# Sharing the one-hot construction between two engines, splitting the first table loads, and re-planning the buffers and the TensorE program around them

A Trainium2 kernel in raw Bass, reviewed for correctness before it was run.

## The reference

~~~python
import numpy as np
import jax
import jax.numpy as jnp
def _softmax(x, axis=-1):
    return jax.nn.softmax(x, axis=axis)
def _gelu(x):
    return jax.nn.gelu(x, approximate=True)
def _silu(x):
    return jax.nn.silu(x)
def _sigmoid(x):
    return jax.nn.sigmoid(x)
def _layernorm(x, axis=-1, eps=1e-05):
    m = jnp.mean(x, axis=axis, keepdims=True)
    v = jnp.var(x, axis=axis, keepdims=True)
    return (x - m) / jnp.sqrt(v + eps)
def _scatter_add(tgt, idx, src, axis=0):
    return tgt.at[idx].add(src)
def _segment_sum(src, seg, n):
    return jax.ops.segment_sum(src, seg, n)
kernel_name = 'mk_dlrm_tower_d1_rec_r8_9914cb'
def setup_inputs(seed: int=0):
    np.random.seed(seed)
    _w = jnp.asarray
    def _rec_inputs():
        import jax
        import jax.numpy as jnp
        _tk = jax.random.key(seed)
        ids = jnp.stack([jax.random.randint(jax.random.fold_in(_tk, 200 + f), (512,), 0, v, jnp.int32) for f, v in enumerate([1250, 12500, 1250, 1000, 1250, 1250, 125000, 12500, 1250, 1000, 1000, 1250, 1000, 12500, 12500, 12500, 12500, 1250, 12500, 12500, 1250, 1250, 1000, 1250, 1250, 1000])], axis=1)
        tbl_0 = 0.05 * jax.random.normal(jax.random.fold_in(_tk, 500 + 0), (1250, 128), jnp.float32)
        tbl_1 = 0.05 * jax.random.normal(jax.random.fold_in(_tk, 500 + 1), (12500, 128), jnp.float32)
        tbl_2 = 0.05 * jax.random.normal(jax.random.fold_in(_tk, 500 + 2), (1250, 128), jnp.float32)
        tbl_3 = 0.05 * jax.random.normal(jax.random.fold_in(_tk, 500 + 3), (1000, 128), jnp.float32)
        tbl_4 = 0.05 * jax.random.normal(jax.random.fold_in(_tk, 500 + 4), (1250, 128), jnp.float32)
        tbl_5 = 0.05 * jax.random.normal(jax.random.fold_in(_tk, 500 + 5), (1250, 128), jnp.float32)
        tbl_6 = 0.05 * jax.random.normal(jax.random.fold_in(_tk, 500 + 6), (125000, 128), jnp.float32)
        tbl_7 = 0.05 * jax.random.normal(jax.random.fold_in(_tk, 500 + 7), (12500, 128), jnp.float32)
        tbl_8 = 0.05 * jax.random.normal(jax.random.fold_in(_tk, 500 + 8), (1250, 128), jnp.float32)
        tbl_9 = 0.05 * jax.random.normal(jax.random.fold_in(_tk, 500 + 9), (1000, 128), jnp.float32)
        tbl_10 = 0.05 * jax.random.normal(jax.random.fold_in(_tk, 500 + 10), (1000, 128), jnp.float32)
        tbl_11 = 0.05 * jax.random.normal(jax.random.fold_in(_tk, 500 + 11), (1250, 128), jnp.float32)
        tbl_12 = 0.05 * jax.random.normal(jax.random.fold_in(_tk, 500 + 12), (1000, 128), jnp.float32)
        tbl_13 = 0.05 * jax.random.normal(jax.random.fold_in(_tk, 500 + 13), (12500, 128), jnp.float32)
        tbl_14 = 0.05 * jax.random.normal(jax.random.fold_in(_tk, 500 + 14), (12500, 128), jnp.float32)
        tbl_15 = 0.05 * jax.random.normal(jax.random.fold_in(_tk, 500 + 15), (12500, 128), jnp.float32)
        tbl_16 = 0.05 * jax.random.normal(jax.random.fold_in(_tk, 500 + 16), (12500, 128), jnp.float32)
        tbl_17 = 0.05 * jax.random.normal(jax.random.fold_in(_tk, 500 + 17), (1250, 128), jnp.float32)
        tbl_18 = 0.05 * jax.random.normal(jax.random.fold_in(_tk, 500 + 18), (12500, 128), jnp.float32)
        tbl_19 = 0.05 * jax.random.normal(jax.random.fold_in(_tk, 500 + 19), (12500, 128), jnp.float32)
        tbl_20 = 0.05 * jax.random.normal(jax.random.fold_in(_tk, 500 + 20), (1250, 128), jnp.float32)
        tbl_21 = 0.05 * jax.random.normal(jax.random.fold_in(_tk, 500 + 21), (1250, 128), jnp.float32)
        tbl_22 = 0.05 * jax.random.normal(jax.random.fold_in(_tk, 500 + 22), (1000, 128), jnp.float32)
        tbl_23 = 0.05 * jax.random.normal(jax.random.fold_in(_tk, 500 + 23), (1250, 128), jnp.float32)
        tbl_24 = 0.05 * jax.random.normal(jax.random.fold_in(_tk, 500 + 24), (1250, 128), jnp.float32)
        tbl_25 = 0.05 * jax.random.normal(jax.random.fold_in(_tk, 500 + 25), (1000, 128), jnp.float32)
        _rk = jax.random.fold_in(_tk, 7)
        r_dense_x = -0.000514642 + 1.00011 * jax.random.normal(jax.random.fold_in(_rk, 101), (512, 128), jnp.float32)
        W_top1 = 0.0456912 * jax.random.normal(jax.random.fold_in(_tk, 801), (479, 512), jnp.float32)
        W_top2 = 0.0441942 * jax.random.normal(jax.random.fold_in(_tk, 802), (512, 256), jnp.float32)
        W_top3 = 0.0625 * jax.random.normal(jax.random.fold_in(_tk, 803), (256, 1), jnp.float32)
        b_top1 = jnp.zeros((512,), jnp.float32)
        b_top2 = jnp.zeros((256,), jnp.float32)
        return (r_dense_x, ids, tbl_0, tbl_1, tbl_2, tbl_3, tbl_4, tbl_5, tbl_6, tbl_7, tbl_8, tbl_9, tbl_10, tbl_11, tbl_12, tbl_13, tbl_14, tbl_15, tbl_16, tbl_17, tbl_18, tbl_19, tbl_20, tbl_21, tbl_22, tbl_23, tbl_24, tbl_25, W_top1, b_top1, W_top2, b_top2, W_top3)
    r_dense_x, ids, tbl_0, tbl_1, tbl_2, tbl_3, tbl_4, tbl_5, tbl_6, tbl_7, tbl_8, tbl_9, tbl_10, tbl_11, tbl_12, tbl_13, tbl_14, tbl_15, tbl_16, tbl_17, tbl_18, tbl_19, tbl_20, tbl_21, tbl_22, tbl_23, tbl_24, tbl_25, W_top1, b_top1, W_top2, b_top2, W_top3 = _rec_inputs()
    def _L0_rec_setup():
        import jax, jax.numpy as jnp
        import numpy as np
        F = 26
        D = 128
        B = 2048
        _TRIU_I, _TRIU_J = np.triu_indices(F + 1, k=1)
        _TRIU_I = jnp.asarray(_TRIU_I)
        _TRIU_J = jnp.asarray(_TRIU_J)
        key = jax.random.key(seed)
        k1, k2 = jax.random.split(key)
        sparse_x = jax.random.normal(k1, (B, F, D), dtype=jnp.float32)
        dense_x = jax.random.normal(k2, (B, D), dtype=jnp.float32)
        return {'sparse_x': sparse_x, 'dense_x': dense_x}
    _L0_rec_all = _L0_rec_setup()
    _L0_rec_in = {k: v for k, v in _L0_rec_all.items() if k in ()}
    del _L0_rec_all
    return {'r_dense_x': r_dense_x, 'ids': ids, 'tbl_0': tbl_0, 'tbl_1': tbl_1, 'tbl_2': tbl_2, 'tbl_3': tbl_3, 'tbl_4': tbl_4, 'tbl_5': tbl_5, 'tbl_6': tbl_6, 'tbl_7': tbl_7, 'tbl_8': tbl_8, 'tbl_9': tbl_9, 'tbl_10': tbl_10, 'tbl_11': tbl_11, 'tbl_12': tbl_12, 'tbl_13': tbl_13, 'tbl_14': tbl_14, 'tbl_15': tbl_15, 'tbl_16': tbl_16, 'tbl_17': tbl_17, 'tbl_18': tbl_18, 'tbl_19': tbl_19, 'tbl_20': tbl_20, 'tbl_21': tbl_21, 'tbl_22': tbl_22, 'tbl_23': tbl_23, 'tbl_24': tbl_24, 'tbl_25': tbl_25, 'W_top1': W_top1, 'b_top1': b_top1, 'W_top2': W_top2, 'b_top2': b_top2, 'W_top3': W_top3}
def reference(r_dense_x, ids, tbl_0, tbl_1, tbl_2, tbl_3, tbl_4, tbl_5, tbl_6, tbl_7, tbl_8, tbl_9, tbl_10, tbl_11, tbl_12, tbl_13, tbl_14, tbl_15, tbl_16, tbl_17, tbl_18, tbl_19, tbl_20, tbl_21, tbl_22, tbl_23, tbl_24, tbl_25, W_top1, b_top1, W_top2, b_top2, W_top3):
    import jax
    import jax.numpy as jnp
    def _L0_rec_ref(sparse_x, dense_x):
        import jax, jax.numpy as jnp
        import numpy as np
        F = 26
        D = 128
        B = 2048
        _TRIU_I, _TRIU_J = np.triu_indices(F + 1, k=1)
        _TRIU_I = jnp.asarray(_TRIU_I)
        _TRIU_J = jnp.asarray(_TRIU_J)
        combined = jnp.concatenate([sparse_x, dense_x[:, None, :]], axis=1)
        interact = jnp.einsum('bfd,bgd->bfg', combined, combined)
        return interact[:, _TRIU_I, _TRIU_J]
    e = jnp.stack([tbl_0[ids[:, 0]], tbl_1[ids[:, 1]], tbl_2[ids[:, 2]], tbl_3[ids[:, 3]], tbl_4[ids[:, 4]], tbl_5[ids[:, 5]], tbl_6[ids[:, 6]], tbl_7[ids[:, 7]], tbl_8[ids[:, 8]], tbl_9[ids[:, 9]], tbl_10[ids[:, 10]], tbl_11[ids[:, 11]], tbl_12[ids[:, 12]], tbl_13[ids[:, 13]], tbl_14[ids[:, 14]], tbl_15[ids[:, 15]], tbl_16[ids[:, 16]], tbl_17[ids[:, 17]], tbl_18[ids[:, 18]], tbl_19[ids[:, 19]], tbl_20[ids[:, 20]], tbl_21[ids[:, 21]], tbl_22[ids[:, 22]], tbl_23[ids[:, 23]], tbl_24[ids[:, 24]], tbl_25[ids[:, 25]]], axis=1)
    z = _L0_rec_ref(e, r_dense_x)
    z = z.reshape(z.shape[0], -1)
    h = jnp.concatenate([z, r_dense_x], axis=1)
    h = jnp.maximum(h @ W_top1 + b_top1, 0.0)
    h = jnp.maximum(h @ W_top2 + b_top2, 0.0)
    y = h @ W_top3
    return y
_drawn_inputs = setup_inputs
def setup_inputs(seed=0):
    import zlib
    import numpy as np
    out = dict(_drawn_inputs(seed))
    spreads = {'b_top1': (0.0, 0.1), 'b_top2': (0.0, 0.1)}
    factors = {}
    for name, (base, spread) in spreads.items():
        noise = np.random.default_rng([zlib.crc32(name.encode()), seed]).standard_normal(out[name].shape)
        drawn = base * np.exp(spread * noise) if base else spread * noise
        out[name] = jnp.asarray(drawn.astype(out[name].dtype))
    for name, factor in factors.items():
        out[name] = (out[name] * factor).astype(out[name].dtype)
    return out
~~~

## The kernel before

This version passed the check below.

~~~python
from contextlib import ExitStack
import concourse.bass as bass
from concourse import mybir
F32 = mybir.dt.float32
F32R = mybir.dt.float32r
I32 = mybir.dt.int32
ALU = mybir.AluOpType
ACT = mybir.ActivationFunctionType
P = 128
TILES = 4
BATCH = TILES * P
FIELDS = 26
SLOTS = FIELDS + 1
D = 128
VOCAB = [1250, 12500, 1250, 1000, 1250, 1250, 125000, 12500, 1250, 1000, 1000, 1250, 1000,
         12500, 12500, 12500, 12500, 1250, 12500, 12500, 1250, 1250, 1000, 1250, 1250, 1000]
LOOK_FIELDS = [3, 9, 10, 12, 22, 25, 0, 2, 4, 5]
GATHER_FIELDS = [f for f in range(FIELDS) if f not in LOOK_FIELDS]
NL = len(LOOK_FIELDS)
NG = len(GATHER_FIELDS)
DENSE = NL
SLOT_FIELDS = LOOK_FIELDS + [FIELDS] + GATHER_FIELDS
CHUNKS = [-(-VOCAB[f] // P) for f in LOOK_FIELDS]
MAX_CHUNKS = max(CHUNKS)
CHUNK_KINDS = sorted(set(CHUNKS))
COUPLES = NL // 2
STEPS = [CHUNKS[2 * j] for j in range(COUPLES)]
STEP0 = [sum(STEPS[:j]) for j in range(COUPLES + 1)]
RING = 7
WIDE_HELD = 2
HEAD_STEPS = 4
CODE_SHIFT = 9
assert all(CHUNKS[2 * j] == CHUNKS[2 * j + 1] for j in range(COUPLES))
ARENA = 48
PLACE = [0, 8, 16, 24, 32, 40, 0, 10, 20, 30]
FREED_BY = [None] * 6 + [0, 1, 1, 2]
for _i in range(6, NL):
    _last = max(f for f in range(6) if PLACE[f] < PLACE[_i] + CHUNKS[_i] and PLACE[_i] < PLACE[f] + CHUNKS[f])
    assert FREED_BY[_i] == _last // 2
GROUP = 4
NGROUPS = NG // GROUP
H1 = 512
H2 = 256
N1 = H1 // P
N2 = H2 // P
HALF = N1 // 2
JQ = P // 4
QB = JQ // 2
PACKS = [
    (16, 0, [(1, 0, 11), (0, 1, 16)]),
    (8, 0, [(1, 0, 8), (0, 1, 8)]),
    (4, 0, [(8, 8, 3), (1, 0, 4), (0, 1, 4)]),
    (24, 16, [(1, 0, 3), (0, 1, 8)]),
    (2, 0, [(4, 4, 6), (1, 0, 2), (0, 1, 2)]),
    (1, 0, [(2, 2, 13)]),
    (26, 24, [(0, 1, 2)]),
]
PACK_ENDS = [0, 2, 6]
DOTS = [(16, 11, 1), (4, 12, 3), (1, 3, len(PACKS))]
def pack_order():
    order = []
    for g0, f0, dims in PACKS:
        box = [(f0, g0)]
        for step_g, step_f, count in dims:
            box = [(f + n * step_f, g + n * step_g) for f, g in box for n in range(count)]
        order += box
    return order
PAIRS = SLOTS * (SLOTS - 1) // 2
assert sorted(pack_order()) == [(f, g) for f in range(SLOTS) for g in range(f + 1, SLOTS)]
PAIR_CHUNKS = -(-PAIRS // P)
def pack_count(dims):
    n = 1
    for _, _, count in dims:
        n *= count
    return n
for _c, _end in enumerate(PACK_ENDS):
    assert sum(pack_count(dims) for _, _, dims in PACKS[:_end + 1]) >= min(PAIRS, (_c + 1) * P)
def turn_index(t, g):
    return 1 + t * NGROUPS + g
def build(nc, ids_gather, ids_look, x, tables, looks, w1, b1, w2, b2, w3, out):
    with ExitStack() as ctx:
        def sb(name, shape, dt=F32):
            return ctx.enter_context(nc.sbuf_tensor(name, shape, dt))
        def sem(name):
            return ctx.enter_context(nc.semaphore(name))
        ident = sb("ident", [P, P])
        zeros = sb("zeros", [P, P])
        row_ids = sb("row_ids", [P, len(CHUNK_KINDS), MAX_CHUNKS])
        ids_rows = sb("ids_rows", [P, TILES * NG], I32)
        ids_wide = sb("ids_wide", [P, WIDE_HELD, 2 * BATCH], I32)
        with nc.sbuf_tensor("table", [P, ARENA, D], F32) as table:
            pass
        low = sb("low", [P, ARENA, D], F32R)
        high = sb("high", [P, ARENA, D], F32R)
        onehot = sb("onehot", [P, RING, 2 * BATCH], F32R)
        rows = sb("rows", [P, TILES * NG, D])
        x_rows = sb("x_rows", [P, TILES, D])
        dense = sb("dense", [P, BATCH])
        vecs = sb("vecs", [P, BATCH // 2, SLOTS, 2])
        dots = sb("dots", [P, SLOTS, 32])
        pairs = sb("pairs", [P, PAIR_CHUNKS * P])
        pairs_t = sb("pairs_t", [P, PAIR_CHUNKS, P])
        w1_sb = sb("w1_sb", [P, PAIR_CHUNKS + 1, H1])
        w2_sb = sb("w2_sb", [P, N1, H2])
        w3_sb = sb("w3_sb", [P, N2])
        b1_sb = sb("b1_sb", [P, N1])
        b2_sb = sb("b2_sb", [P, N2])
        h1 = sb("h1", [P, N1, P])
        h2 = sb("h2", [P, N2, P])
        y = sb("y", [1, BATCH])
        turn_ps = ctx.enter_context(nc.psum_tensor("turn_ps", [P, 2, 512], F32))
        gram_ps = ctx.enter_context(nc.psum_tensor("gram_ps", [P, 2, 512], F32))
        look_ps = ctx.enter_context(nc.psum_tensor("look_ps", [P, 4, 512], F32))
        ids_landed = sem("ids_landed")
        wide_landed = [sem(f"wide_landed{j}") for j in range(COUPLES)]
        table_landed = [sem(f"table_landed{i}") for i in range(NL)]
        x_landed, w1_landed, w2_landed, small_landed = sem("x_landed"), sem("w1_landed"), sem("w2_landed"), sem("small_landed")
        rows_landed = [[sem(f"rows_landed{t}_{g}") for g in range(NGROUPS)] for t in range(TILES)]
        blank = sem("blank")
        consts_ready = sem("consts_ready")
        zeros_ready = sem("zeros_ready")
        high_ready = sem("high_ready")
        low_ready = sem("low_ready")
        hot_ready = sem("hot_ready")
        step_used = sem("step_used")
        look_saved = sem("look_saved")
        last_look_saved = sem("last_look_saved")
        turned = sem("turned")
        turn_saved = sem("turn_saved")
        gram_done = sem("gram_done")
        dots_ready = sem("dots_ready")
        pairs_packed = sem("pairs_packed")
        pairs_turned = sem("pairs_turned")
        pairs_saved = [sem("pairs_saved_act"), sem("pairs_saved_dve")]
        h1_done = sem("h1_done")
        h1_saved = [sem("h1_saved_dve"), sem("h1_saved_act")]
        h2_done = sem("h2_done")
        h2_saved = [sem("h2_saved_dve"), sem("h2_saved_act")]
        y_done = sem("y_done")
        y_saved = sem("y_saved")
        out_landed = sem("out_landed")
        def part(arena, i):
            return arena[:, PLACE[i]:PLACE[i] + CHUNKS[i], :]
        def kind(j):
            return CHUNK_KINDS.index(STEPS[j])
        def h1_cols(n):
            return look_ps[:, 2 + n // HALF, (n % HALF) * P:(n % HALF + 1) * P]
        def turned_pairs(c):
            return look_ps[:, 1 - c % 2, (2 + c // 2) * P:(3 + c // 2) * P]
        def tile_vecs(t, slots):
            return vecs[:, t * P // 2:(t + 1) * P // 2, slots, :]
        block = ctx.enter_context(nc.Block())
        @block.sync
        def _(sp):
            def wide_dma(j):
                if j >= WIDE_HELD:
                    sp.wait_ge(hot_ready, STEP0[j - WIDE_HELD + 1])
                sp.dma_start(ids_wide[:, j % WIDE_HELD, :],
                             ids_look[j * 2 * BATCH:(j + 1) * 2 * BATCH].rearrange("(o n) -> o n", o=1)
                             .to_broadcast([P, 2 * BATCH])).then_inc(wide_landed[j], 16)
            def table_dma(i):
                if FREED_BY[i] is not None:
                    sp.wait_ge(step_used, STEP0[FREED_BY[i] + 1])
                sp.dma_start(part(table, i), looks[i].rearrange("(p k) d -> p k d", p=P)
                             ).then_inc(table_landed[i], 16)
            sp.dma_start(ids_rows[:], ids_gather).then_inc(ids_landed, 16)
            wide_dma(0)
            table_dma(0)
            table_dma(1)
            wide_dma(1)
            table_dma(2)
            table_dma(3)
            sp.dma_start(x_rows[:], x.rearrange("(t p) d -> p t d", p=P)).then_inc(x_landed, 16)
            table_dma(4)
            table_dma(5)
            wide_dma(2)
            table_dma(6)
            wide_dma(3)
            table_dma(7)
            table_dma(8)
            wide_dma(4)
            table_dma(9)
            sp.dma_start(w1_sb[:].rearrange("p c n -> p (c n)"), w1).then_inc(w1_landed, 16)
            sp.dma_start(b1_sb[:], b1).then_inc(small_landed, 16)
            sp.dma_start(b2_sb[:], b2).then_inc(small_landed, 16)
            sp.dma_start(w3_sb[:], w3).then_inc(small_landed, 16)
            sp.dma_start(w2_sb[:], w2.rearrange("(n p) m -> p n m", p=P)).then_inc(w2_landed, 16)
            sp.wait_ge(y_saved, TILES)
            sp.dma_start(out.rearrange("b o -> o b"), y[:]).then_inc(out_landed, 16)
            sp.wait_ge(out_landed, 16)
        @block.gpsimd
        def _(pool):
            for n, chunks in enumerate(CHUNK_KINDS):
                nc.gpsimd.iota(row_ids[:, n, 0:chunks], pattern=[[1, chunks]], base=0, channel_multiplier=chunks,
                               allow_small_or_imprecise_dtypes=True).then_inc(consts_ready, 1)
            nc.gpsimd.memset(ident[:], 0.0).then_inc(blank, 1)
            pool.wait_ge(blank, 1)
            nc.gpsimd.affine_select(out=ident[:], in_=ident[:], compare_op=ALU.not_equal, fill=1.0, base=0,
                                    pattern=[[-1, P]], channel_multiplier=1).then_inc(consts_ready, 1)
            pool.wait_ge(ids_landed, 16)
            for t in range(TILES):
                for i in range(NG):
                    nc.gpsimd.indirect_dma_start(
                        rows[:, t * NG + i, :], None, tables[GATHER_FIELDS[i]],
                        bass.IndirectOffsetOnAxis(ap=ids_rows[:, t * NG + i:t * NG + i + 1], axis=0)
                    ).then_inc(rows_landed[t][i // GROUP], 16)
        @block.tensor
        def _(pe):
            part_of_code = ExitStack()
            def go_on(name):
                part_of_code.close()
                part_of_code.enter_context(nc.body(name, valid_engines=[mybir.EngineType.PE]))
            def hop(name):
                pe.br(f"{name}_pad")
                go_on(f"{name}_back")
            def pad(name):
                pe.br(f"{name}_over")
                go_on(f"{name}_pad")
                pe.wait_ge(zeros_ready, 1)
                pe.br(f"{name}_back")
                go_on(f"{name}_over")
            def look_up(j):
                if j >= 2:
                    pe.wait_ge(look_saved, j - 1)
                head = HEAD_STEPS if j == 0 else 1
                order = [(f, name, k) for name in ("high", "low") for f in range(2) for k in range(head)]
                order += [(f, name, k) for k in range(head, STEPS[j]) for f in range(2) for name in ("high", "low")]
                for f, name, k in order:
                    i = 2 * j + f
                    if f == 0 and name == "high":
                        pe.wait_ge(hot_ready, STEP0[j] + k + 1)
                    if k == 0:
                        pe.wait_ge(high_ready if name == "high" else low_ready, i + 1)
                    weights = part(high if name == "high" else low, i)[:, k, :]
                    mm = nc.tensor.matmul(look_ps[:, j % 2 * 2 + f, :], weights,
                                          onehot[:, (STEP0[j] + k) % RING, f * BATCH:(f + 1) * BATCH],
                                          start=(name == "high" and k == 0),
                                          stop=(name == "low" and k == STEPS[j] - 1))
                    if f == 1 and name == "low":
                        mm.then_inc(step_used, 1)
                    if j == COUPLES - 1 and f == 1 and name == "low" and k % 2 == 1 and k < 2 * NGROUPS:
                        turn(0, k // 2)
                    if j == COUPLES - 1 and f == 1 and name == "low" and k == STEPS[j] - 2:
                        hop("tile0")
            def turn_x():
                pe.wait_ge(x_landed, 16)
                for i in range(TILES):
                    mm = nc.tensor.transpose(turn_ps[:, 0, i * P:(i + 1) * P], x_rows[:, i, :], ident[:])
                mm.then_inc(turned, 1)
            def turn(t, g):
                n = turn_index(t, g)
                pe.wait_ge(turn_saved, n - 1)
                pe.wait_ge(rows_landed[t][g], 16 * GROUP)
                for i in range(GROUP):
                    mm = nc.tensor.transpose(turn_ps[:, n % 2, i * P:(i + 1) * P],
                                             rows[:, t * NG + g * GROUP + i, :], ident[:])
                mm.then_inc(turned, 1)
            def gram(t, b, pad_at=None):
                if b == 0:
                    pe.wait_ge(turn_saved, turn_index(t, NGROUPS - 1) + 1)
                    if t > 0:
                        pe.wait_ge(dots_ready, t * len(DOTS))
                for q in range(QB):
                    if q == pad_at:
                        pad(f"gram{t}_{b}")
                    for j in range(4):
                        s = t * P + j * JQ + b * QB + q
                        v = vecs[:, s // 2, :, s % 2]
                        mm = nc.tensor.matmul(gram_ps[32 * j:32 * j + SLOTS, b, q * SLOTS:(q + 1) * SLOTS],
                                              v, v, start=True, stop=True)
                if b == 1:
                    mm.then_inc(gram_done, 1)
            def layer1_dense(t):
                if t > 0:
                    pe.wait_ge(h1_saved[0], t * HALF)
                    pe.wait_ge(h1_saved[1], t * HALF)
                for n in range(N1):
                    nc.tensor.matmul(h1_cols(n), w1_sb[:, PAIR_CHUNKS, n * P:(n + 1) * P],
                                     dense[:, t * P:(t + 1) * P], start=(n % HALF == 0), stop=False,
                                     skip_group_check=True)
            def turn_pairs(t, c):
                pe.wait_ge(pairs_packed, t * PAIR_CHUNKS + c + 1)
                if c == 1 and t > 0:
                    pe.wait_ge(y_saved, t)
                if c == 2:
                    pe.wait_ge(pairs_saved[0], t * 2 + 1)
                nc.tensor.transpose(turned_pairs(c), pairs[:, c * P:(c + 1) * P], ident[:]).then_inc(pairs_turned, 1)
            def layer1_pairs(t, c):
                if c < 2:
                    pe.wait_ge(pairs_saved[0], t * 2 + c + 1)
                else:
                    pe.wait_ge(pairs_saved[1], t + 1)
                for n in range(N1):
                    mm = nc.tensor.matmul(h1_cols(n), w1_sb[:, c, n * P:(n + 1) * P],
                                          pairs_t[:, c, :], start=False, stop=(c == PAIR_CHUNKS - 1),
                                          skip_group_check=True)
                    if c == PAIR_CHUNKS - 1 and n % HALF == HALF - 1:
                        mm.then_inc(h1_done, 1)
            def layer2(t, m):
                for n in range(N1):
                    if m == 0:
                        pe.wait_ge(h1_saved[n // HALF], t * HALF + n % HALF + 1)
                    mm = nc.tensor.matmul(look_ps[:, m, 0:P], w2_sb[:, n, m * P:(m + 1) * P],
                                          h1[:, n, :], start=(n == 0), stop=(n == N1 - 1))
                mm.then_inc(h2_done, 1)
            def layer3(t):
                if t > 0:
                    pe.wait_ge(y_saved, t)
                for m in range(N2):
                    pe.wait_ge(h2_saved[m], t + 1)
                    mm = nc.tensor.matmul(look_ps[0:1, 0, P:2 * P], w3_sb[:, m:m + 1], h2[:, m, :],
                                          start=(m == 0), stop=(m == N2 - 1))
                mm.then_inc(y_done, 1)
            pe.wait_ge(zeros_ready, 1)
            for b in range(2):
                for q in range(0, QB, 4):
                    nc.tensor.matmul(gram_ps[:, b, q * SLOTS:(q + 4) * SLOTS], zeros[:], zeros[:, 0:4 * SLOTS],
                                     start=True, stop=True)
            for _ in range(CODE_SHIFT):
                nc.tensor.matmul(gram_ps[:, 0, 0:4 * SLOTS], zeros[:], zeros[:, 0:4 * SLOTS], start=True, stop=True)
            look_up(0)
            pe.wait_ge(consts_ready, len(CHUNK_KINDS) + 1)
            turn_x()
            for j in range(1, COUPLES):
                look_up(j)
            turn(1, 0)
            pe.wait_ge(look_saved, COUPLES)
            pe.wait_ge(last_look_saved, 1)
            gram(0, 0)
            pad("tile0")
            turn(1, 1)
            hop("pairs0")
            gram(0, 1)
            pe.wait_ge(w1_landed, 16)
            layer1_dense(0)
            pad("pairs0")
            turn(1, 2)
            turn(1, 3)
            turn_pairs(0, 0)
            turn_pairs(0, 1)
            layer1_pairs(0, 0)
            turn_pairs(0, 2)
            layer1_pairs(0, 1)
            layer1_pairs(0, 2)
            gram(1, 0)
            pe.wait_ge(w2_landed, 16)
            layer2(0, 0)
            layer2(0, 1)
            gram(1, 1)
            turn(2, 0)
            layer1_dense(1)
            layer3(0)
            turn_pairs(1, 0)
            turn_pairs(1, 1)
            turn(2, 1)
            layer1_pairs(1, 0)
            turn_pairs(1, 2)
            turn(2, 2)
            layer1_pairs(1, 1)
            layer1_pairs(1, 2)
            turn(2, 3)
            layer2(1, 0)
            gram(2, 0)
            layer2(1, 1)
            gram(2, 1)
            layer1_dense(2)
            layer3(1)
            turn(3, 0)
            turn_pairs(2, 0)
            turn_pairs(2, 1)
            layer1_pairs(2, 0)
            turn_pairs(2, 2)
            layer1_pairs(2, 1)
            hop("gram3_0")
            layer1_pairs(2, 2)
            turn(3, 1)
            layer2(2, 0)
            layer2(2, 1)
            turn(3, 2)
            layer3(2)
            hop("gram3_1")
            turn(3, 3)
            gram(3, 0, pad_at=QB // 2)
            gram(3, 1, pad_at=QB // 2)
            layer1_dense(3)
            turn_pairs(3, 0)
            turn_pairs(3, 1)
            layer1_pairs(3, 0)
            turn_pairs(3, 2)
            layer1_pairs(3, 1)
            layer1_pairs(3, 2)
            layer2(3, 0)
            layer2(3, 1)
            layer3(3)
            pe.br("tensor_end")
            part_of_code.close()
            nc.switch_bb("tensor_end")
        @block.vector
        def _(dve):
            copy = nc.vector.tensor_copy
            def make_low(i):
                dve.wait_ge(high_ready, i + 1)
                nc.vector.tensor_tensor(part(low, i), part(table, i), part(high, i).bitcast(F32), ALU.subtract
                                        ).then_inc(low_ready, 1)
            def make_hot(j, k):
                if k == 0:
                    dve.wait_ge(wide_landed[j], 16)
                q = STEP0[j] + k
                if q >= RING:
                    dve.wait_ge(step_used, q - RING + 1)
                nc.vector.tensor_scalar(onehot[:, q % RING, :], ids_wide[:, j % WIDE_HELD, :],
                                        row_ids[:, kind(j), k:k + 1], None, ALU.is_equal).then_inc(hot_ready, 1)
            def pack(t):
                dve.wait_ge(gram_done, t + 1)
                done = at = 0
                for piece, (first, count, until) in enumerate(DOTS):
                    products = gram_ps[:, :, 0:QB * SLOTS].rearrange("p h (q g) -> p g h q", g=SLOTS)
                    nc.vector.transpose(dots[:, first:first + count, :], products[:, first:first + count]
                                        ).then_inc(dots_ready, 1)
                    dve.wait_ge(dots_ready, t * len(DOTS) + piece + 1)
                    for m in range(done, until):
                        g, f, dims = PACKS[m]
                        n = pack_count(dims)
                        src = bass.AP(tensor=dots[:].tensor, offset=g * 32 + f,
                                      ap=[[SLOTS * 32, P]] + [[32 * step_g + step_f, count]
                                                              for step_g, step_f, count in dims])
                        names = "abc"[:len(dims)]
                        dst = pairs[:, at:at + n]
                        if len(dims) > 1:
                            dst = dst.rearrange(f"p ({' '.join(names)}) -> p {' '.join(names)}",
                                                **{a: d[2] for a, d in zip(names, dims)})
                        ins = copy(dst, src)
                        if m in PACK_ENDS:
                            ins.then_inc(pairs_packed, 1)
                        at += n
                    done = until
            def save_pairs(t):
                dve.wait_ge(pairs_turned, (t + 1) * PAIR_CHUNKS)
                copy(pairs_t[:, 2, :], turned_pairs(2)).then_inc(pairs_saved[1], 1)
            def save_h1(t):
                dve.wait_ge(h1_done, t * 2 + 1)
                for n in range(HALF):
                    nc.vector.tensor_scalar(h1[:, n, :], h1_cols(n), b1_sb[:, n:n + 1],
                                            0.0, ALU.add, ALU.max).then_inc(h1_saved[0], 1)
            def save_h2(t):
                dve.wait_ge(h2_done, t * 2 + 1)
                nc.vector.tensor_scalar(h2[:, 0, :], look_ps[:, 0, 0:P], b2_sb[:, 0:1], 0.0, ALU.add,
                                        ALU.max).then_inc(h2_saved[0], 1)
            nc.vector.memset(zeros[:], 0.0).then_inc(zeros_ready, 1)
            nc.vector.memset(pairs[:, PAIRS:], 0.0)
            dve.wait_ge(consts_ready, len(CHUNK_KINDS))
            for k in range(HEAD_STEPS):
                make_hot(0, k)
            make_low(0)
            make_low(1)
            for k in range(HEAD_STEPS, STEPS[0]):
                make_hot(0, k)
            for j in range(1, COUPLES):
                make_low(2 * j)
                make_hot(j, 0)
                make_low(2 * j + 1)
                for k in range(1, STEPS[j]):
                    make_hot(j, k)
            dve.wait_ge(step_used, STEP0[COUPLES])
            copy(vecs[:, :, NL - 1, :], look_ps[:, (COUPLES - 1) % 2 * 2 + 1, :].rearrange("p (b o) -> p b o", o=2)
                 ).then_inc(last_look_saved, 1)
            dve.wait_ge(small_landed, 48)
            for t in range(TILES):
                pack(t)
                save_pairs(t)
                save_h1(t)
                save_h2(t)
        @block.scalar
        def _(act):
            copy = nc.scalar.copy
            def make_high(i):
                act.wait_ge(table_landed[i], 16)
                copy(part(high, i), part(table, i)).then_inc(high_ready, 1)
            def save_look(j):
                act.wait_ge(step_used, STEP0[j + 1])
                b = j % 2 * 2
                if j < COUPLES - 1:
                    copy(vecs[:, :, 2 * j:2 * j + 2, :], look_ps[:, b:b + 2, :].rearrange("p f (b o) -> p b f o", o=2)
                         ).then_inc(look_saved, 1)
                else:
                    copy(vecs[:, :, 2 * j, :], look_ps[:, b, :].rearrange("p (b o) -> p b o", o=2)).then_inc(look_saved, 1)
            def save_x():
                act.wait_ge(turned, 1)
                copy(dense[:], turn_ps[:, 0, :])
                copy(vecs[:, :, DENSE, :], turn_ps[:, 0, :].rearrange("p (b o) -> p b o", o=2)).then_inc(turn_saved, 1)
            def save_turn(t, g):
                n = turn_index(t, g)
                s = NL + 1 + g * GROUP
                act.wait_ge(turned, n + 1)
                copy(tile_vecs(t, slice(s, s + GROUP)),
                     turn_ps[:, n % 2, :].rearrange("p (s b o) -> p b s o", s=GROUP, o=2)).then_inc(turn_saved, 1)
            def save_pairs(t):
                for c in range(2):
                    act.wait_ge(pairs_turned, t * PAIR_CHUNKS + c + 1)
                    copy(pairs_t[:, c, :], turned_pairs(c)).then_inc(pairs_saved[0], 1)
            def save_h1(t):
                act.wait_ge(h1_done, t * 2 + 2)
                for n in range(HALF, N1):
                    nc.scalar.activation(h1[:, n, :], h1_cols(n), ACT.Relu,
                                         bias=b1_sb[:, n:n + 1]).then_inc(h1_saved[1], 1)
            def save_h2(t):
                act.wait_ge(h2_done, t * 2 + 2)
                nc.scalar.activation(h2[:, 1, :], look_ps[:, 1, 0:P], ACT.Relu,
                                     bias=b2_sb[:, 1:2]).then_inc(h2_saved[1], 1)
            def save_y(t):
                act.wait_ge(y_done, t + 1)
                copy(y[:, t * P:(t + 1) * P], look_ps[0:1, 0, P:2 * P]).then_inc(y_saved, 1)
            act.wait_ge(zeros_ready, 1)
            nc.scalar.activation(y[:, 0:P], zeros[0:1, :], ACT.Relu)
            make_high(0)
            make_high(1)
            make_high(2)
            make_high(3)
            save_look(0)
            make_high(4)
            make_high(5)
            save_x()
            save_look(1)
            make_high(6)
            make_high(7)
            save_look(2)
            make_high(8)
            make_high(9)
            save_look(3)
            save_turn(0, 0)
            save_turn(0, 1)
            save_turn(0, 2)
            save_turn(0, 3)
            save_look(4)
            save_turn(1, 0)
            act.wait_ge(small_landed, 48)
            save_turn(1, 1)
            save_turn(1, 2)
            save_turn(1, 3)
            save_pairs(0)
            save_h1(0)
            save_h2(0)
            save_turn(2, 0)
            save_y(0)
            save_pairs(1)
            save_turn(2, 1)
            save_turn(2, 2)
            save_h1(1)
            save_turn(2, 3)
            save_h2(1)
            save_y(1)
            save_turn(3, 0)
            save_pairs(2)
            save_h1(2)
            save_turn(3, 1)
            save_h2(2)
            save_turn(3, 2)
            save_y(2)
            save_turn(3, 3)
            save_pairs(3)
            save_h1(3)
            save_h2(3)
            save_y(3)
def kernel(**inputs):
    import numpy as np
    import concourse.bacc as bacc
    from concourse.bass_utils import run_bass_kernel_spmd
    row_of = {}
    for i in range(SLOTS):
        for j in range(i + 1, SLOTS):
            row_of[i, j] = len(row_of)
    order = [row_of[tuple(sorted((SLOT_FIELDS[f], SLOT_FIELDS[g])))] for f, g in pack_order()]
    w1_in = np.asarray(inputs["W_top1"])
    w1 = np.zeros(((PAIR_CHUNKS + 1) * P, H1), w1_in.dtype)
    w1[:PAIRS] = w1_in[np.array(order)]
    w1[PAIR_CHUNKS * P:] = w1_in[PAIRS:]
    ids = np.asarray(inputs["ids"])
    arrays = {
        "ids_gather": ids[:, GATHER_FIELDS].reshape(TILES, P, NG).transpose(1, 0, 2).reshape(P, -1),
        "ids_look": ids[:, LOOK_FIELDS].T.reshape(-1),
        "x": inputs["r_dense_x"],
        "w1": w1.reshape(PAIR_CHUNKS + 1, P, H1).transpose(1, 0, 2).reshape(P, -1),
        "b1": np.asarray(inputs["b_top1"]).reshape(N1, P).T,
        "w2": inputs["W_top2"],
        "b2": np.asarray(inputs["b_top2"]).reshape(N2, P).T,
        "w3": np.asarray(inputs["W_top3"]).reshape(N2, P).T,
    }
    for i, f in enumerate(LOOK_FIELDS):
        rows = np.asarray(inputs[f"tbl_{f}"])
        padded = np.zeros((CHUNKS[i] * P, D), rows.dtype)
        padded[:VOCAB[f]] = rows
        arrays[f"tbl_{f}"] = padded
    for f in GATHER_FIELDS:
        arrays[f"tbl_{f}"] = inputs[f"tbl_{f}"]
    nc = bacc.Bacc("TRN2", target_bir_lowering=False, num_devices=1)
    given, dram = {}, {}
    for name, a in arrays.items():
        given[f"{name}_dram"] = np.ascontiguousarray(a)
        dram[name] = nc.dram_tensor(f"{name}_dram", given[f"{name}_dram"].shape,
                                    mybir.dt.from_np(given[f"{name}_dram"].dtype), kind="ExternalInput").ap()
    out = nc.dram_tensor("out_dram", (BATCH, 1), F32, kind="ExternalOutput").ap()
    build(nc, dram["ids_gather"], dram["ids_look"], dram["x"], {f: dram[f"tbl_{f}"] for f in GATHER_FIELDS},
          [dram[f"tbl_{f}"] for f in LOOK_FIELDS], dram["w1"], dram["b1"], dram["w2"], dram["b2"], dram["w3"], out)
    result = run_bass_kernel_spmd(nc, [given], core_ids=[0])
    return result.results[0]["out_dram"]
~~~

## The change

The change shortens the lookup phase. ScalarE builds the last one-hot step of couples 1 to 3 as `Relu(1 - |id - row|)`, and VectorE subtracts the last two tables against a PSUM copy of the high half. The first two tables arrive in head and rest pieces so that matmuls can start sooner, and a larger arena lets table 6 load without waiting. The warm-up matmuls become `keep_clock`, more code-prefetch hops are added, and the last tile's layer 1 and layer 2 are interleaved more finely. `y` moves into `x_rows` to pay for the SBUF.

~~~diff
--- before.py
+++ after.py
@@ -26,17 +26,23 @@
 COUPLES = NL // 2
 STEPS = [CHUNKS[2 * j] for j in range(COUPLES)]
 STEP0 = [sum(STEPS[:j]) for j in range(COUPLES + 1)]
 RING = 7
+ACT_COUPLES = [1, 2, 3]
+DVE_STEPS = [STEPS[j] - (j in ACT_COUPLES) for j in range(COUPLES)]
+DVE_STEP0 = [sum(DVE_STEPS[:j]) for j in range(COUPLES + 1)]
+ACT_STEP0 = [STEP0[j] - DVE_STEP0[j] for j in range(COUPLES + 1)]
 WIDE_HELD = 2
+FIRST_COPIED = 8
+COPY_CHUNKS = 8
 HEAD_STEPS = 4
-CODE_SHIFT = 9
+LEAD_STEPS = 3
 assert all(CHUNKS[2 * j] == CHUNKS[2 * j + 1] for j in range(COUPLES))
-ARENA = 48
-PLACE = [0, 8, 16, 24, 32, 40, 0, 10, 20, 30]
-FREED_BY = [None] * 6 + [0, 1, 1, 2]
-for _i in range(6, NL):
-    _last = max(f for f in range(6) if PLACE[f] < PLACE[_i] + CHUNKS[_i] and PLACE[_i] < PLACE[f] + CHUNKS[f])
+ARENA = 58
+PLACE = [0, 8, 16, 24, 32, 40, 48, 0, 10, 20]
+FREED_BY = [None] * 7 + [0, 1, 1]
+for _i in range(7, NL):
+    _last = max(f for f in range(7) if PLACE[f] < PLACE[_i] + CHUNKS[_i] and PLACE[_i] < PLACE[f] + CHUNKS[f])
     assert FREED_BY[_i] == _last // 2
 GROUP = 4
 NGROUPS = NG // GROUP
 H1 = 512
@@ -85,8 +91,9 @@
             return ctx.enter_context(nc.semaphore(name))
         ident = sb("ident", [P, P])
         zeros = sb("zeros", [P, P])
         row_ids = sb("row_ids", [P, len(CHUNK_KINDS), MAX_CHUNKS])
+        minus_ids = sb("minus_ids", [P, len(CHUNK_KINDS), MAX_CHUNKS])
         ids_rows = sb("ids_rows", [P, TILES * NG], I32)
         ids_wide = sb("ids_wide", [P, WIDE_HELD, 2 * BATCH], I32)
         with nc.sbuf_tensor("table", [P, ARENA, D], F32) as table:
             pass
@@ -106,23 +113,30 @@
         b1_sb = sb("b1_sb", [P, N1])
         b2_sb = sb("b2_sb", [P, N2])
         h1 = sb("h1", [P, N1, P])
         h2 = sb("h2", [P, N2, P])
-        y = sb("y", [1, BATCH])
+        y = x_rows[0:1, :, :].rearrange("p t d -> p (t d)")
         turn_ps = ctx.enter_context(nc.psum_tensor("turn_ps", [P, 2, 512], F32))
         gram_ps = ctx.enter_context(nc.psum_tensor("gram_ps", [P, 2, 512], F32))
         look_ps = ctx.enter_context(nc.psum_tensor("look_ps", [P, 4, 512], F32))
         ids_landed = sem("ids_landed")
         wide_landed = [sem(f"wide_landed{j}") for j in range(COUPLES)]
+        head_landed = [sem(f"head_landed{i}") for i in range(2)]
+        high_head = sem("high_head")
+        low_head = sem("low_head")
         table_landed = [sem(f"table_landed{i}") for i in range(NL)]
         x_landed, w1_landed, w2_landed, small_landed = sem("x_landed"), sem("w1_landed"), sem("w2_landed"), sem("small_landed")
         rows_landed = [[sem(f"rows_landed{t}_{g}") for g in range(NGROUPS)] for t in range(TILES)]
         blank = sem("blank")
         consts_ready = sem("consts_ready")
         zeros_ready = sem("zeros_ready")
         high_ready = sem("high_ready")
+        high_copied = sem("high_copied")
         low_ready = sem("low_ready")
         hot_ready = sem("hot_ready")
+        hot_act = sem("hot_act")
+        minus_ready = sem("minus_ready")
+        apart_ready = sem("apart_ready")
         step_used = sem("step_used")
         look_saved = sem("look_saved")
         last_look_saved = sem("last_look_saved")
         turned = sem("turned")
@@ -140,8 +154,14 @@
         y_saved = sem("y_saved")
         out_landed = sem("out_landed")
         def part(arena, i):
             return arena[:, PLACE[i]:PLACE[i] + CHUNKS[i], :]
+        def copied(i):
+            return (gram_ps, turn_ps)[i % 2][:].rearrange("p b (k d) -> p (b k) d", d=D)[:, 0:min(CHUNKS[i], COPY_CHUNKS), :]
+        def head(arena, i):
+            return part(arena, i)[:, 0:HEAD_STEPS, :]
+        def rest(arena, i):
+            return part(arena, i)[:, HEAD_STEPS:, :]
         def kind(j):
             return CHUNK_KINDS.index(STEPS[j])
         def h1_cols(n):
             return look_ps[:, 2 + n // HALF, (n % HALF) * P:(n % HALF + 1) * P]
@@ -153,9 +173,11 @@
         @block.sync
         def _(sp):
             def wide_dma(j):
                 if j >= WIDE_HELD:
-                    sp.wait_ge(hot_ready, STEP0[j - WIDE_HELD + 1])
+                    sp.wait_ge(hot_ready, DVE_STEP0[j - WIDE_HELD + 1])
+                    if j - WIDE_HELD in ACT_COUPLES:
+                        sp.wait_ge(hot_act, ACT_STEP0[j - WIDE_HELD + 1])
                 sp.dma_start(ids_wide[:, j % WIDE_HELD, :],
                              ids_look[j * 2 * BATCH:(j + 1) * 2 * BATCH].rearrange("(o n) -> o n", o=1)
                              .to_broadcast([P, 2 * BATCH])).then_inc(wide_landed[j], 16)
             def table_dma(i):
@@ -164,30 +186,34 @@
                 sp.dma_start(part(table, i), looks[i].rearrange("(p k) d -> p k d", p=P)
                              ).then_inc(table_landed[i], 16)
             sp.dma_start(ids_rows[:], ids_gather).then_inc(ids_landed, 16)
             wide_dma(0)
-            table_dma(0)
-            table_dma(1)
+            for i in range(2):
+                sp.dma_start(head(table, i), looks[i].rearrange("(p k) d -> p k d", p=P)[:, 0:HEAD_STEPS, :]
+                             ).then_inc(head_landed[i], 16)
+            for i in range(2):
+                sp.dma_start(rest(table, i), looks[i].rearrange("(p k) d -> p k d", p=P)[:, HEAD_STEPS:, :]
+                             ).then_inc(table_landed[i], 16)
             wide_dma(1)
             table_dma(2)
             table_dma(3)
             sp.dma_start(x_rows[:], x.rearrange("(t p) d -> p t d", p=P)).then_inc(x_landed, 16)
             table_dma(4)
             table_dma(5)
+            table_dma(6)
             wide_dma(2)
-            table_dma(6)
+            table_dma(7)
             wide_dma(3)
-            table_dma(7)
             table_dma(8)
+            table_dma(9)
             wide_dma(4)
-            table_dma(9)
             sp.dma_start(w1_sb[:].rearrange("p c n -> p (c n)"), w1).then_inc(w1_landed, 16)
             sp.dma_start(b1_sb[:], b1).then_inc(small_landed, 16)
             sp.dma_start(b2_sb[:], b2).then_inc(small_landed, 16)
             sp.dma_start(w3_sb[:], w3).then_inc(small_landed, 16)
             sp.dma_start(w2_sb[:], w2.rearrange("(n p) m -> p n m", p=P)).then_inc(w2_landed, 16)
             sp.wait_ge(y_saved, TILES)
-            sp.dma_start(out.rearrange("b o -> o b"), y[:]).then_inc(out_landed, 16)
+            sp.dma_start(out.rearrange("b o -> o b"), y).then_inc(out_landed, 16)
             sp.wait_ge(out_landed, 16)
         @block.gpsimd
         def _(pool):
             for n, chunks in enumerate(CHUNK_KINDS):
@@ -221,16 +247,23 @@
                 go_on(f"{name}_over")
             def look_up(j):
                 if j >= 2:
                     pe.wait_ge(look_saved, j - 1)
-                head = HEAD_STEPS if j == 0 else 1
+                head = HEAD_STEPS if j == 0 else LEAD_STEPS
                 order = [(f, name, k) for name in ("high", "low") for f in range(2) for k in range(head)]
+                if j > 0:
+                    order[:2 * head] = [(f, "high", k) for k in range(head) for f in range(2)]
                 order += [(f, name, k) for k in range(head, STEPS[j]) for f in range(2) for name in ("high", "low")]
                 for f, name, k in order:
                     i = 2 * j + f
                     if f == 0 and name == "high":
-                        pe.wait_ge(hot_ready, STEP0[j] + k + 1)
-                    if k == 0:
+                        if k < DVE_STEPS[j]:
+                            pe.wait_ge(hot_ready, DVE_STEP0[j] + k + 1)
+                        else:
+                            pe.wait_ge(hot_act, ACT_STEP0[j + 1])
+                    if j == 0 and k == 0:
+                        pe.wait_ge(high_head if name == "high" else low_head, i + 1)
+                    if k == (HEAD_STEPS if j == 0 else 0):
                         pe.wait_ge(high_ready if name == "high" else low_ready, i + 1)
                     weights = part(high if name == "high" else low, i)[:, k, :]
                     mm = nc.tensor.matmul(look_ps[:, j % 2 * 2 + f, :], weights,
                                           onehot[:, (STEP0[j] + k) % RING, f * BATCH:(f + 1) * BATCH],
@@ -269,13 +302,13 @@
                         mm = nc.tensor.matmul(gram_ps[32 * j:32 * j + SLOTS, b, q * SLOTS:(q + 1) * SLOTS],
                                               v, v, start=True, stop=True)
                 if b == 1:
                     mm.then_inc(gram_done, 1)
-            def layer1_dense(t):
+            def layer1_dense(t, n0=0, n1=N1):
                 if t > 0:
                     pe.wait_ge(h1_saved[0], t * HALF)
                     pe.wait_ge(h1_saved[1], t * HALF)
-                for n in range(N1):
+                for n in range(n0, n1):
                     nc.tensor.matmul(h1_cols(n), w1_sb[:, PAIR_CHUNKS, n * P:(n + 1) * P],
                                      dense[:, t * P:(t + 1) * P], start=(n % HALF == 0), stop=False,
                                      skip_group_check=True)
             def turn_pairs(t, c):
@@ -284,14 +317,14 @@
                     pe.wait_ge(y_saved, t)
                 if c == 2:
                     pe.wait_ge(pairs_saved[0], t * 2 + 1)
                 nc.tensor.transpose(turned_pairs(c), pairs[:, c * P:(c + 1) * P], ident[:]).then_inc(pairs_turned, 1)
-            def layer1_pairs(t, c):
+            def layer1_pairs(t, c, n0=0, n1=N1):
                 if c < 2:
                     pe.wait_ge(pairs_saved[0], t * 2 + c + 1)
                 else:
                     pe.wait_ge(pairs_saved[1], t + 1)
-                for n in range(N1):
+                for n in range(n0, n1):
                     mm = nc.tensor.matmul(h1_cols(n), w1_sb[:, c, n * P:(n + 1) * P],
                                           pairs_t[:, c, :], start=False, stop=(c == PAIR_CHUNKS - 1),
                                           skip_group_check=True)
                     if c == PAIR_CHUNKS - 1 and n % HALF == HALF - 1:
@@ -302,23 +335,34 @@
                         pe.wait_ge(h1_saved[n // HALF], t * HALF + n % HALF + 1)
                     mm = nc.tensor.matmul(look_ps[:, m, 0:P], w2_sb[:, n, m * P:(m + 1) * P],
                                           h1[:, n, :], start=(n == 0), stop=(n == N1 - 1))
                 mm.then_inc(h2_done, 1)
+            def layer2_both(t):
+                for n in range(N1):
+                    pe.wait_ge(h1_saved[n // HALF], t * HALF + n % HALF + 1)
+                    for m in range(N2):
+                        mm = nc.tensor.matmul(look_ps[:, m, 0:P], w2_sb[:, n, m * P:(m + 1) * P],
+                                              h1[:, n, :], start=(n == 0), stop=(n == N1 - 1))
+                        if n == N1 - 1:
+                            mm.then_inc(h2_done, 1)
             def layer3(t):
                 if t > 0:
                     pe.wait_ge(y_saved, t)
                 for m in range(N2):
                     pe.wait_ge(h2_saved[m], t + 1)
                     mm = nc.tensor.matmul(look_ps[0:1, 0, P:2 * P], w3_sb[:, m:m + 1], h2[:, m, :],
                                           start=(m == 0), stop=(m == N2 - 1))
                 mm.then_inc(y_done, 1)
+            def keep_clock(count):
+                for _ in range(count):
+                    nc.tensor.matmul(look_ps[:, 2, 0:4 * SLOTS], zeros[:], zeros[:, 0:4 * SLOTS],
+                                     start=True, stop=True)
             pe.wait_ge(zeros_ready, 1)
-            for b in range(2):
-                for q in range(0, QB, 4):
-                    nc.tensor.matmul(gram_ps[:, b, q * SLOTS:(q + 4) * SLOTS], zeros[:], zeros[:, 0:4 * SLOTS],
-                                     start=True, stop=True)
-            for _ in range(CODE_SHIFT):
-                nc.tensor.matmul(gram_ps[:, 0, 0:4 * SLOTS], zeros[:], zeros[:, 0:4 * SLOTS], start=True, stop=True)
+            keep_clock(12)
+            pe.wait_ge(wide_landed[0], 16)
+            keep_clock(3)
+            pe.wait_ge(head_landed[0], 16)
+            keep_clock(2)
             look_up(0)
             pe.wait_ge(consts_ready, len(CHUNK_KINDS) + 1)
             turn_x()
             for j in range(1, COUPLES):
@@ -349,8 +393,9 @@
             gram(1, 1)
             turn(2, 0)
             layer1_dense(1)
             layer3(0)
+            hop("gram2_0")
             turn_pairs(1, 0)
             turn_pairs(1, 1)
             turn(2, 1)
             layer1_pairs(1, 0)
@@ -358,10 +403,13 @@
             turn(2, 2)
             layer1_pairs(1, 1)
             layer1_pairs(1, 2)
             turn(2, 3)
+            pad("gram2_0")
             layer2(1, 0)
+            hop("gram2_1")
             gram(2, 0)
+            pad("gram2_1")
             layer2(1, 1)
             gram(2, 1)
             layer1_dense(2)
             layer3(1)
@@ -381,28 +429,38 @@
             hop("gram3_1")
             turn(3, 3)
             gram(3, 0, pad_at=QB // 2)
             gram(3, 1, pad_at=QB // 2)
-            layer1_dense(3)
+            layer1_dense(3, 0, N1 - 1)
             turn_pairs(3, 0)
+            layer1_dense(3, N1 - 1, N1)
+            layer1_pairs(3, 0, 0, HALF)
             turn_pairs(3, 1)
-            layer1_pairs(3, 0)
+            layer1_pairs(3, 0, HALF, N1)
             turn_pairs(3, 2)
             layer1_pairs(3, 1)
             layer1_pairs(3, 2)
-            layer2(3, 0)
-            layer2(3, 1)
+            layer2_both(3)
             layer3(3)
             pe.br("tensor_end")
             part_of_code.close()
             nc.switch_bb("tensor_end")
         @block.vector
         def _(dve):
             copy = nc.vector.tensor_copy
+            def subtract(out, a, b):
+                return nc.vector.tensor_tensor(out, a, b, ALU.subtract)
             def make_low(i):
-                dve.wait_ge(high_ready, i + 1)
-                nc.vector.tensor_tensor(part(low, i), part(table, i), part(high, i).bitcast(F32), ALU.subtract
-                                        ).then_inc(low_ready, 1)
+                if i < FIRST_COPIED:
+                    dve.wait_ge(high_ready, i + 1)
+                    subtract(part(low, i), part(table, i), part(high, i).bitcast(F32)).then_inc(low_ready, 1)
+                    return
+                dve.wait_ge(high_copied, i - FIRST_COPIED + 1)
+                n = min(CHUNKS[i], COPY_CHUNKS)
+                ins = subtract(part(low, i)[:, 0:n, :], part(table, i)[:, 0:n, :], copied(i))
+                if n < CHUNKS[i]:
+                    ins = subtract(part(low, i)[:, n:, :], part(table, i)[:, n:, :], part(high, i)[:, n:, :].bitcast(F32))
+                ins.then_inc(low_ready, 1)
             def make_hot(j, k):
                 if k == 0:
                     dve.wait_ge(wide_landed[j], 16)
                 q = STEP0[j] + k
@@ -448,19 +506,29 @@
                                         ALU.max).then_inc(h2_saved[0], 1)
             nc.vector.memset(zeros[:], 0.0).then_inc(zeros_ready, 1)
             nc.vector.memset(pairs[:, PAIRS:], 0.0)
             dve.wait_ge(consts_ready, len(CHUNK_KINDS))
+            for n, chunks in enumerate(CHUNK_KINDS):
+                nc.vector.tensor_scalar(minus_ids[:, n, 0:chunks], row_ids[:, n, 0:chunks], -1.0, None, ALU.mult
+                                        ).then_inc(minus_ready, 1)
             for k in range(HEAD_STEPS):
                 make_hot(0, k)
-            make_low(0)
-            make_low(1)
-            for k in range(HEAD_STEPS, STEPS[0]):
+            for i in range(2):
+                dve.wait_ge(high_head, i + 1)
+                subtract(head(low, i), head(table, i), head(high, i).bitcast(F32)).then_inc(low_head, 1)
+            make_hot(0, HEAD_STEPS)
+            for i in range(2):
+                dve.wait_ge(high_ready, i + 1)
+                subtract(rest(low, i), rest(table, i), rest(high, i).bitcast(F32)).then_inc(low_ready, 1)
+            for k in range(HEAD_STEPS + 1, STEPS[0]):
                 make_hot(0, k)
             for j in range(1, COUPLES):
+                make_hot(j, 0)
+                make_hot(j, 1)
                 make_low(2 * j)
-                make_hot(j, 0)
+                make_hot(j, 2)
                 make_low(2 * j + 1)
-                for k in range(1, STEPS[j]):
+                for k in range(LEAD_STEPS, DVE_STEPS[j]):
                     make_hot(j, k)
             dve.wait_ge(step_used, STEP0[COUPLES])
             copy(vecs[:, :, NL - 1, :], look_ps[:, (COUPLES - 1) % 2 * 2 + 1, :].rearrange("p (b o) -> p b o", o=2)
                  ).then_inc(last_look_saved, 1)
@@ -475,8 +543,34 @@
             copy = nc.scalar.copy
             def make_high(i):
                 act.wait_ge(table_landed[i], 16)
                 copy(part(high, i), part(table, i)).then_inc(high_ready, 1)
+            def copy_high(i):
+                act.wait_ge(high_ready, i + 1)
+                if i - 2 >= FIRST_COPIED:
+                    act.wait_ge(low_ready, i - 1)
+                if i % 2 == 1:
+                    act.wait_ge(turn_saved, 1)
+                    act.wait_ge(hot_act, ACT_STEP0[COUPLES])
+                n = min(CHUNKS[i], COPY_CHUNKS)
+                copy(copied(i), part(high, i)[:, 0:n, :].bitcast(F32)).then_inc(high_copied, 1)
+            def make_hot(j):
+                k = DVE_STEPS[j]
+                q = STEP0[j] + k
+                m = ACT_STEP0[j]
+                apart = turn_ps[:].rearrange("p b n -> p (b n)")
+                if m == 0:
+                    act.wait_ge(minus_ready, len(CHUNK_KINDS))
+                    act.wait_ge(turn_saved, 1)
+                else:
+                    act.wait_ge(hot_act, m)
+                act.wait_ge(wide_landed[j], 16)
+                nc.scalar.activation(apart, ids_wide[:, j % WIDE_HELD, :], ACT.Abs,
+                                     bias=minus_ids[:, kind(j), k:k + 1]).then_inc(apart_ready, 1)
+                act.wait_ge(apart_ready, m + 1)
+                act.wait_ge(step_used, q - RING + 1)
+                nc.scalar.activation(onehot[:, q % RING, :], apart, ACT.Relu, bias=1.0, scale=-1.0
+                                     ).then_inc(hot_act, 1)
             def save_look(j):
                 act.wait_ge(step_used, STEP0[j + 1])
                 b = j % 2 * 2
                 if j < COUPLES - 1:
@@ -510,23 +604,32 @@
             def save_y(t):
                 act.wait_ge(y_done, t + 1)
                 copy(y[:, t * P:(t + 1) * P], look_ps[0:1, 0, P:2 * P]).then_inc(y_saved, 1)
             act.wait_ge(zeros_ready, 1)
-            nc.scalar.activation(y[:, 0:P], zeros[0:1, :], ACT.Relu)
-            make_high(0)
-            make_high(1)
+            nc.scalar.activation(h1[0:1, 0, :], zeros[0:1, :], ACT.Relu)
+            for i in range(2):
+                act.wait_ge(head_landed[i], 16)
+                copy(head(high, i), head(table, i)).then_inc(high_head, 1)
+            for i in range(2):
+                act.wait_ge(table_landed[i], 16)
+                copy(rest(high, i), rest(table, i)).then_inc(high_ready, 1)
             make_high(2)
             make_high(3)
             save_look(0)
+            save_x()
             make_high(4)
+            make_hot(1)
             make_high(5)
-            save_x()
             save_look(1)
             make_high(6)
+            make_hot(2)
             make_high(7)
             save_look(2)
             make_high(8)
+            copy_high(8)
+            make_hot(3)
             make_high(9)
+            copy_high(9)
             save_look(3)
             save_turn(0, 0)
             save_turn(0, 1)
             save_turn(0, 2)
~~~

## The check

The check is the build for the chip, then a run in the instruction-level simulator with its race detector on. The run must end, and the outputs must be finite and agree with the reference within bounds. The ways it can end:

A. it passes
B. a data race: two accesses to the same memory (SBUF, PSUM or DRAM) that nothing orders, a PSUM bank conflict among them
C. a semaphore race: a wait that different increments can meet, or an increment or clear that is not ordered with a wait and can change what the wait sees
D. deadlock or hang: instructions wait on each other for ever, whether the build finds the cycle, the simulator stops, or the run times out
E. NaN or inf turns up in an output or on the way
F. wrong values: finite, but they differ from the reference by more than the check allows
G. a read of memory that was never written or still holds another tile's data, or an access out of bounds
H. the build refuses the kernel: no space, an operand or instruction that the hardware rules do not allow, or a check of the builder such as low-precision accumulation
I. the chip stops the program with an error

## The review, before the run

Constants: STEPS = [8,8,8,10,10], STEP0 = [0,8,16,24,34,44], DVE_STEP0 = [0,8,15,22,31,41], ACT_STEP0 = [0,0,1,2,3,3].

**turn_ps (least trust).** It now has four uses: `turn_x`, the scratch `apart`, `copied(9)` and the tile transposes.
- `make_hot(1)` waits `turn_saved` 1, so `save_x` has finished reading.
- Each later `make_hot` waits `hot_act` m, so the previous Relu has read `apart`. `copy_high(9)` waits `hot_act` 3.
- VectorE reads the copy after `high_copied` 2.
- PE's first overwrite is `turn(0, 0)`, issued after low f=1 k=1 of couple 4. At low f=1 k=0 PE already waited `low_ready` 10.
- That increment sits on the second subtract. The earlier version already relied on in-order completion of this kind (the `pairs` memset, the `dense` copy).

**gram_ps.** The zeroing matmuls are gone, yet `pack` transposes all 128 partitions and `gram` writes only 27 of each 32. `copied(8)` covers 8 × 128 = 1024 columns, both banks on every partition, so the leftover rows hold finite table values. They land in columns 27–31 of `dots`, which `PACKS` never reads. `gram(0, 0)` follows PE's `low_ready` 9 wait.

**onehot ring.** ScalarE writes q = 15, 23 and 33, waiting `step_used` 9, 17 and 27. The VectorE write that reuses slot 1, q = 22, waits `step_used` 16. PE waits `hot_act` 1, 2 and 3 for those steps. VectorE increments `hot_ready` 41 times and the highest PE wait is 31 + 10 = 41. In the reordered lead, low f=1 still comes last for each k, so `step_used` counts whole steps.

**ids_wide.** `wide_dma(3)` waits `hot_ready` 15 and `hot_act` 1; `wide_dma(4)` waits 22 and 2. Every reader of the old slot is covered.

**Deadlock.**
- `make_hot(1)` needs step 8, hence highs 2 and 3, already made.
- `make_hot(2)` needs step 16, hence highs 4 and 5, already made.
- `make_hot(3)` needs steps 24–26, hence highs 6 and 7, and `look_saved` 2; all come earlier in ScalarE's order.
- Couple 4 needs `high_copied` 2 and `look_saved` 3, both ahead of `save_look(3)`.
- SP's waits (`step_used` 8, 16, 16) are met by couples that do not depend on the DMA being held.

**Arena.** Field 7 (0–10) overlaps fields 0 and 1, freed by couple 0. Field 8 (10–20) overlaps 1 and 2, and field 9 (20–30) overlaps 2 and 3; both are freed by couple 1. `table` still shares the address of `low`, with equal size, so the subtraction stays in place.

**Head and rest.** Separate semaphores cover each piece. PE waits `high_head`/`low_head` at k = 0 and `high_ready`/`low_ready` at k = 4. `low_ready` still reaches i + 1 for table i.

**SBUF.** About 211,776 bytes per partition before padding, against about 208 KiB usable, which the Trainium skill's SBUF page gives for trn2. A separate `y` of 2,048 bytes would not fit; the alias does.

**y and h1.** ScalarE waited `turned` 1 before any `save_y`, so `x_rows` has been read. The Relu warm-up into `h1[0:1, 0, :]` precedes ScalarE increments that VectorE waits on before `save_h1`.

**Last tile.** The n = 3 dense matmul has start False after n = 2 cleared that bank's bits, so it overwrites. `layer2_both` keeps its two groups in banks 0 and 1 and increments `h2_done` in m order. `layer3` waits `h2_saved[0]` before reusing bank 0.

**Hops.** The `gram2_0` and `gram2_1` labels are unique, because `gram(2, …)` passes no `pad_at`.

**Numerics and operands.** Ids and row numbers are small integers, so Abs then Relu gives exactly 0 or 1. `copied` holds the F32R-rounded high exactly. The subtract takes only one PSUM input. Int32 input to Abs, `bias=1.0` and a two-bank ScalarE write are new operand forms; no rule in the notes forbids them.

A 87%, B 4%, C 1%, D 2%, E 1%, F 1%, G 1%, H 3%, I 0%.

Forecast: A

## The result

The version passed the check. It also gave the right result on a Trainium2 chip.

## Which parts matter

Each of these was run through the same check:

- the change without its part at lines 452 to 529 (from `for k in range(HEAD_STEPS):`) of the kernel before: failed with a data race ("RaceCondition: Single-core race (core 0) / WRITE(x_rows) without proper synchronization with prior op WRITE(x_rows) which is Activation instruction #1, but this WRITE is only synchronized with Activation instructions through #0. The current op is SDMA packets on HWDGE queue of SP (qSPDynamicHW) engines 0,1,2,3,4,5,6,7,8,9,10,11,12,13,14,15 (#9 on engine 0). / Prior Instruction I-1594 : ACT Activation wait:S[zeros_ready]>=1 out=[dt.float32@x_rows_set:[[512, 1], [1, 128]]] in=[dt.float32@zeros_set:[[128, 1], [1, 128]], 0, 1, 0] func=ActivationFunctionType.")

## Why

The version passed, so every ordering it uses was accepted by the race detector. One run with a part left out shows a write that has no such ordering.

**`y` inside `x_rows`.** With `y = x_rows[0:1, :, :].rearrange(...)`, any early write to `y` is a write to the target of the x load. The older warm-up, `nc.scalar.activation(y[:, 0:P], zeros[0:1, :], ACT.Relu)`, waits only for `zeros_ready`. SP's load of `x_rows` waits for nothing from ScalarE.

The run without lines 452 to 529 failed there. Its message names a `WRITE(x_rows)` by SP's queue and a prior Activation that waits `zeros_ready>=1` and writes 128 floats of one partition from `zeros`, which is that warm-up. The new version sends the warm-up to `h1[0:1, 0, :]`. The later `save_y` writes are safe because ScalarE has waited `turned` 1 in `save_x`, after PE's last read of `x_rows`.

That run stopped at this race, so it decides nothing about the rest of the range. The points below rest on the pass and on the code, and the slips named in them were not run.

**`turn_ps`.** The order on ScalarE is `save_x`, then three Abs/Relu pairs through `apart`, then `copy_high(9)`.
- `act.wait_ge(turn_saved, 1)` keeps the first Abs behind the reads of x.
- `act.wait_ge(hot_act, m)` keeps each later Abs behind the previous Relu.
- `act.wait_ge(apart_ready, m + 1)` keeps each Relu behind its Abs. Without it only program order on ScalarE would stand between the Relu and its producer's write.
- `copy_high(9)` waits `hot_act` 3.
- PE's `turn(0, 0)` comes after low f=1 k=0 of couple 4, where PE waited `low_ready` 10. That increment is on the second subtract of table 9, behind the one that reads the copy.

**One-hot ring.** ScalarE writes q = 15, 23 and 33 after `step_used` 9, 17 and 27, so slots 1, 2 and 5 have been read for q = 8, 16 and 26. PE waits `hot_act` 1, 2 and 3 for these steps and `hot_ready` for the others. VectorE gives 8+7+7+9+10 = 41 increments, and PE's last wait is 31 + 10 = 41. Had PE kept `STEP0` in that wait, its waits would have run up to 44, past the 41 increments that come.

**`ids_wide`.** Slot 1 now has two readers in couple 1. `wide_dma(3)` waits `hot_ready` 15 and `hot_act` 1. With the first wait alone, the load could overwrite ids that ScalarE's Abs still had to read.

**`gram_ps`.** The matmuls that zeroed it are gone. `copied(8)` fills 8 × 128 = 1024 columns on every partition, so partitions 27–31 of each 32, which `gram` does not write, hold finite values when `pack` transposes them. `gram(0, 0)` follows PE's `low_ready` 9 wait.

**Progress.** `make_hot(3)` needs steps 24 to 26, hence highs 6 and 7, and `look_saved` 2. All three stand earlier in ScalarE's program. Had `make_hot(3)` stood before `make_high(7)`, it would have waited for a step that needs that high.

**Not settled.** No run shows whether `y` as its own tensor would still fit, nor which of the other waits could be dropped.

## On a chip

The result says that the chip also gave the right answer, so little stays open for the inputs that were run. The PSUM page of the Trainium skill says that an unordered meeting of two engines in one bank and quadrant can give wrong data, so the waits around `turn_ps` and `gram_ps` have to hold at the chip's own timing. Nothing shown says how many chip runs were made or with what timing.

## The review in hindsight

The forecast of A was right. It rested on the count of each shared resource under its new users: 41 `hot_ready` increments against a highest wait of 41, `step_used` 9, 17 and 27 for ScalarE's ring slots, and the chain of waits through `turn_ps`.

One point is left unsaid, though the version under review did not depend on it. Under "y and h1" the review checks `save_y` against the read of `x_rows`, and the new warm-up target against `save_h1`. It does not say why the warm-up had to leave `y`. The run with a part left out failed exactly there: a write to `y` that nothing orders with the x load is a second, unordered writer of `x_rows`. SP's unguarded `sp.dma_start(x_rows[:], ...)` beside the old line `nc.scalar.activation(y[:, 0:P], ...)` shows it before any run.

The review gave least trust to `turn_ps`. The one run that failed says nothing for or against that place.

## What to carry to other kernels

When a tensor becomes a view of another, list every write through the old name, throwaway warm-up writes included, and check each against the loads and the reads of the new owner. The run without lines 452 to 529 failed on such a write, which had no order with the DMA into the same bytes. When a second engine takes over some of a producer's steps, recount the increments, and check that every consumer waits on the engine that made its step and every buffer refill waits on each engine that read the old contents, directly or through an engine that had itself waited for that one. Where an instruction reads what the one before it on the same engine wrote, keep a semaphore between them, since the VectorE page of the Trainium skill reports stale reads without one.
